# Placement and operands of the filler matmuls that keep TensorE busy during the recurrent layer

A Trainium2 kernel in raw Bass, reviewed for correctness before it was run.

## The reference

~~~python
import numpy as np
import jax
import jax.numpy as jnp
def _softmax(x, axis=-1):
    return jax.nn.softmax(x, axis=axis)
def _gelu(x):
    return jax.nn.gelu(x, approximate=True)
def _silu(x):
    return jax.nn.silu(x)
def _sigmoid(x):
    return jax.nn.sigmoid(x)
def _layernorm(x, axis=-1, eps=1e-05):
    m = jnp.mean(x, axis=axis, keepdims=True)
    v = jnp.var(x, axis=axis, keepdims=True)
    return (x - m) / jnp.sqrt(v + eps)
def _scatter_add(tgt, idx, src, axis=0):
    return tgt.at[idx].add(src)
def _segment_sum(src, seg, n):
    return jax.ops.segment_sum(src, seg, n)
kernel_name = 'mk_cond_resid_d2_seqx_r4_c0d4d3'
def setup_inputs(seed: int=0):
    np.random.seed(seed)
    _w = jnp.asarray
    def _rec_inputs():
        import jax
        import jax.numpy as jnp
        _rk = jax.random.key(seed)
        x = -0.0003929 + 0.9999 * jax.random.normal(jax.random.fold_in(_rk, 1), (64, 64, 256), jnp.float32)
        _lenS = 64 - jax.random.randint(jax.random.fold_in(_rk, 7), (64,), 0, max(1, 64 // 4) + 1, jnp.int32)
        _lenS2 = 64 - jax.random.randint(jax.random.fold_in(_rk, 8), (64,), 0, max(1, 64 // 4) + 1, jnp.int32)
        cond_1024 = 0.00782532 + 1.00527 * jax.random.normal(jax.random.fold_in(_rk, 11), (64, 256), jnp.float32)
        return (x, cond_1024)
    x, cond_1024 = _rec_inputs()
    def _L0_cond_setup():
        import jax, jax.numpy as jnp
        import numpy as np
        EPS = 1e-08
        key = jax.random.key(seed)
        ks = jax.random.split(key, 8)
        B, S, D, H = (8, 512, 256, 256)
        scale = 1.0 / np.sqrt(D)
        return {'input_seq': jax.random.normal(ks[0], (B, S, D), dtype=jnp.float32), 'initial_hidden': jax.random.normal(ks[1], (B, H), dtype=jnp.float32), 'W_f': jax.random.normal(ks[2], (H, D), dtype=jnp.float32) * scale, 'b_f': jnp.zeros((H,), dtype=jnp.float32), 'W_i': jax.random.normal(ks[3], (H, D), dtype=jnp.float32) * scale, 'b_i': jnp.zeros((H,), dtype=jnp.float32), 'W_h': jax.random.normal(ks[4], (H, D), dtype=jnp.float32) * scale, 'b_h': jnp.zeros((H,), dtype=jnp.float32)}
    _L0_cond_all = _L0_cond_setup()
    _L0_cond_in = {k: v for k, v in _L0_cond_all.items() if k in ('W_f', 'b_f', 'W_i', 'b_i', 'W_h', 'b_h')}
    del _L0_cond_all
    def _L1_cond_setup():
        import jax, jax.numpy as jnp
        import numpy as np
        N, T, D, H = (128, 128, 256, 256)
        key = jax.random.key(seed)
        k1, k2, k3, k4 = jax.random.split(key, 4)
        x = jax.random.normal(k1, (N, T, D), dtype=jnp.float32)
        h0 = jax.random.normal(k2, (N, H), dtype=jnp.float32)
        Wx = jax.random.normal(k3, (D, H), dtype=jnp.float32) / np.sqrt(D)
        Wh = jax.random.normal(k4, (H, H), dtype=jnp.float32) / np.sqrt(H)
        b = jnp.zeros((H,), dtype=jnp.float32)
        return {'x': x, 'h0': h0, 'Wx': Wx, 'Wh': Wh, 'b': b}
    _L1_cond_all = _L1_cond_setup()
    _L1_cond_in = {k: v for k, v in _L1_cond_all.items() if k in ('Wx', 'Wh', 'b')}
    del _L1_cond_all
    return {'x': x, 'cond_1024': cond_1024, 'L0_cond_W_f': _L0_cond_in['W_f'], 'L0_cond_b_f': _L0_cond_in['b_f'], 'L0_cond_W_i': _L0_cond_in['W_i'], 'L0_cond_b_i': _L0_cond_in['b_i'], 'L0_cond_W_h': _L0_cond_in['W_h'], 'L0_cond_b_h': _L0_cond_in['b_h'], 'L1_cond_Wx': _L1_cond_in['Wx'], 'L1_cond_Wh': _L1_cond_in['Wh'], 'L1_cond_b': _L1_cond_in['b']}
def reference(x, cond_1024, L0_cond_W_f, L0_cond_b_f, L0_cond_W_i, L0_cond_b_i, L0_cond_W_h, L0_cond_b_h, L1_cond_Wx, L1_cond_Wh, L1_cond_b):
    import jax
    import jax.numpy as jnp
    def _L0_cond_ref(input_seq, initial_hidden, W_f, b_f, W_i, b_i, W_h, b_h):
        import jax, jax.numpy as jnp
        import numpy as np
        EPS = 1e-08
        forget_gate = jax.nn.sigmoid(jnp.einsum('bsd,hd->bsh', input_seq, W_f) + b_f)
        input_gate = jax.nn.sigmoid(jnp.einsum('bsd,hd->bsh', input_seq, W_i) + b_i)
        gate_sum = forget_gate + input_gate + EPS
        forget_norm = forget_gate / gate_sum
        input_norm = input_gate / gate_sum
        candidate = jnp.einsum('bsd,hd->bsh', input_seq, W_h) + b_h
        new_info = input_norm * candidate
        log_ret = jnp.log(forget_norm + EPS)
        log_cumprod = jnp.cumsum(log_ret, axis=1)
        B, _, H = log_cumprod.shape
        padded = jnp.concatenate([jnp.zeros((B, 1, H), dtype=log_cumprod.dtype), log_cumprod], axis=1)
        scaling = jnp.exp(log_cumprod[:, -1:, :] - padded[:, :-1, :])
        hidden = jnp.cumsum(scaling * new_info, axis=1)
        hidden = hidden + jnp.exp(log_cumprod) * initial_hidden[:, None, :]
        return hidden
    def _L1_cond_ref(x, h0, Wx, Wh, b):
        import jax, jax.numpy as jnp
        import numpy as np
        N, T, D, H = (128, 128, 256, 256)
        xp = jnp.einsum('ntd,dh->nth', x, Wx) + b
        def step(prev_h, xp_t):
            next_h = jnp.tanh(xp_t + prev_h @ Wh)
            return (next_h, next_h)
        _, h = jax.lax.scan(step, h0, jnp.swapaxes(xp, 0, 1))
        return jnp.swapaxes(h, 0, 1)
    x = x + _L0_cond_ref(x, cond_1024, L0_cond_W_f, L0_cond_b_f, L0_cond_W_i, L0_cond_b_i, L0_cond_W_h, L0_cond_b_h)
    x = x + _L1_cond_ref(x, cond_1024, L1_cond_Wx, L1_cond_Wh, L1_cond_b)
    return x
_drawn_inputs = setup_inputs
def setup_inputs(seed=0):
    import zlib
    import numpy as np
    out = dict(_drawn_inputs(seed))
    spreads = {'L0_cond_b_f': (0.0, 0.8),
     'L0_cond_b_i': (0.0, 0.8),
     'L0_cond_b_h': (0.0, 0.8),
     'L1_cond_b': (0.0, 0.1)}
    factors = {}
    for name, (base, spread) in spreads.items():
        noise = np.random.default_rng([zlib.crc32(name.encode()), seed]).standard_normal(out[name].shape)
        drawn = base * np.exp(spread * noise) if base else spread * noise
        out[name] = jnp.asarray(drawn.astype(out[name].dtype))
    for name, factor in factors.items():
        out[name] = (out[name] * factor).astype(out[name].dtype)
    return out
~~~

## The kernel before

This version passed the check below.

~~~python
from contextlib import ExitStack
import concourse.bass as bass
from concourse import mybir
F32 = mybir.dt.float32
F32R = mybir.dt.float32r
BF16 = mybir.dt.bfloat16
ALU = mybir.AluOpType
ACT = mybir.ActivationFunctionType
P = 128
B = 64
S = 64
D = 256
HALVES = D // P
T = 8
NCH = S // T
COLS = T * B
RING = 4
SUF = 3
EPS = 1e-8
WARM_UP = 9
def build(nc, x, cond, w_f, b_f, w_i, b_i, w_h, b_h, wx, wh, b_x, out):
    with ExitStack() as ctx:
        def sb(name, shape, dt=F32):
            return ctx.enter_context(nc.sbuf_tensor(name, shape, dt))
        def sem(name):
            return ctx.enter_context(nc.semaphore(name))
        x_rows = sb("x_rows", [P, 2, T // 2 * D])
        o_rows = x_rows
        d_first = x_rows[:, 0, :].rearrange("p (a c) -> p a c", a=2)
        x_hi = sb("x_hi", [P, NCH, HALVES, COLS], F32R)
        x_lo = sb("x_lo", [P, NCH, HALVES, COLS], F32R)
        r_d = sb("r_d", [P, NCH + 1, HALVES, COLS])
        q_s = sb("q_s", [P, NCH, HALVES, COLS])
        den = sb("den", [P, RING, HALVES, COLS])
        suf = sb("suf", [P, SUF, HALVES, COLS])
        h_t = sb("h_t", [P, 2, HALVES, COLS])
        w_rows = h_t[:, :, :, :].rearrange("p n a c -> p (n a c)")[:, 0:3 * HALVES * D]\
            .rearrange("p (g a d) -> p g a d", g=3, a=HALVES)
        wt_hi = sb("wt_hi", [P, 3, HALVES, D], F32R)
        wt_lo = sb("wt_lo", [P, 3, HALVES, D], F32R)
        wx_f = sb("wx_f", [P, HALVES, D])
        wx_hi = sb("wx_hi", [P, HALVES, D], F32R)
        wx_lo = sb("wx_lo", [P, HALVES, D], F32R)
        wh_f = sb("wh_f", [P, HALVES, D])
        cond_rows = sb("cond_rows", [B, D])
        bias = sb("bias", [P, 3, HALVES])
        bx_rows = sb("bx_rows", [3, D])
        bx_rest = sb("bx_rest", [3, D])
        bx_part = sb("bx_part", [3, D], BF16)
        bx_part2 = sb("bx_part2", [3, D], BF16)
        bx_3 = sb("bx_3", [3, D], BF16)
        ones = sb("ones", [3, COLS], BF16)
        ident = sb("ident", [P, P])
        eps_col = sb("eps_col", [P, 1])
        first = sb("first", [P, 1])
        ps = ctx.enter_context(nc.psum_tensor("ps", [P, 8, COLS], F32))
        XT, CAND = 4, 6
        WT, H0T, WARM = (0, 6, 7), 3, 2
        x_landed = [sem(f"x_landed{q}") for q in range(2)]
        w_landed = [sem(f"w_landed{g}") for g in range(3)]
        cond_landed = sem("cond_landed")
        wx_landed = sem("wx_landed")
        wh_landed = sem("wh_landed")
        bias_landed = sem("bias_landed")
        bx_landed = sem("bx_landed")
        zeroed = sem("zeroed")
        ident_ready = sem("ident_ready")
        wt_in_psum = sem("wt_in_psum")
        wt_hi_ready = sem("wt_hi_ready")
        wt_lo_ready = sem("wt_lo_ready")
        h0_ready = sem("h0_ready")
        bx_step = sem("bx_step")
        bx_ready = sem("bx_ready")
        xt_in_psum = sem("xt_in_psum")
        x_hi_ready = sem("x_hi_ready")
        x_lo_ready = sem("x_lo_ready")
        gate_in_psum = sem("gate_in_psum")
        gate_ready = sem("gate_ready")
        den_ready = sem("den_ready")
        ln_ready = sem("ln_ready")
        inv_ready = sem("inv_ready")
        u_ready = sem("u_ready")
        u_first_ready = sem("u_first_ready")
        r_ready = sem("r_ready")
        r_last_ready = sem("r_last_ready")
        ones_ready = sem("ones_ready")
        suf_steps = sem("suf_steps")
        i_inv_ready = sem("i_inv_ready")
        i_inv_second_ready = sem("i_inv_second_ready")
        q_ready = sem("q_ready")
        q_last_ready = sem("q_last_ready")
        cand_in_psum = sem("cand_in_psum")
        w_ready = [sem(f"w_ready{a}") for a in range(HALVES)]
        w_first_ready = sem("w_first_ready")
        w_second_ready = sem("w_second_ready")
        cand_moved = sem("cand_moved")
        w_moved_ready = sem("w_moved_ready")
        s_steps = sem("s_steps")
        d_steps = sem("d_steps")
        x_sum_ready = sem("x_sum_ready")
        xd_ready = sem("xd_ready")
        x1_ready = sem("x1_ready")
        x1_hi_ready = sem("x1_hi_ready")
        x1_lo_ready = sem("x1_lo_ready")
        z_in_psum = sem("z_in_psum")
        h_ready = sem("h_ready")
        o_ready = sem("o_ready")
        o_in_psum = sem("o_in_psum")
        o_rows_ready = sem("o_rows_ready")
        o_last_ready = sem("o_last_ready")
        o_last_in_psum = sem("o_last_in_psum")
        o_last_rows_ready = sem("o_last_rows_ready")
        o_stored = [sem(f"o_stored{q}") for q in range(2)]
        def chunk_rows(tensor, c):
            return tensor[:, c * T:(c + 1) * T, :].rearrange("b (j k) d -> j b (k d)", j=2)
        def cols(t, n=1):
            return slice(t * B, (t + n) * B)
        def half_cols(th):
            return cols(th * T // 2, T // 2)
        def d_of(c):
            return d_first if c == 0 else r_d[:, c + 1]
        def last_out_psum(k):
            at = k % 2 * D if k < 2 else 0
            return ps[:, 4 * (NCH % 2) + (2, 2, 3, 0)[k], at:at + D]
        def chunk_of(n):
            return NCH - 1 - n
        CAND_ORDER = [7, 6, 5, 0, 4, 3, 1, 2]
        CAND_BANK = [CAND, CAND, CAND, XT, 0, 2, CAND, 0]
        EARLY_AFTER = {2: 0, 4: 1, 6: 2}
        EARLY = len(EARLY_AFTER)
        def split_after(c):
            if c == 0:
                return {1: (0, 1), 5: (1, 0), 6: (1, 1)}
            if c == 1:
                return {4: (2, 0), 5: (2, 1)}
            if c == 2:
                return {0: (3, 0), 1: (3, 1), 6: (4, 0), 7: (4, 1)}
            return {5: (c + 2, 0), 6: (c + 2, 1)} if c + 2 < NCH else {}
        OUT_STEPS = [(), (5, 6), (2, 3), (4, 5)]
        TRANSPOSES = [[0] * 16,
                      [0] * 9 + [2] * 4 + [0] * 3,
                      [0] * 3 + [2] * 4 + [0] * 9,
                      [0] * 7 + [2] * 4 + [0] * 5]
        PIECES = [[0] * 16,
                  [0] * 13 + [9, 6, 9],
                  [0] * 7 + [3] * 6 + [2] * 3,
                  [0] + [2] * 6 + [0] * 4 + [3, 2, 3, 2, 2]]
        MOVED = {4: x_rows[:, 1, :].rearrange("p (a c) -> p a c", a=2), 3: h_t[:, 1], 2: den[:, RING - 1]}
        MOVED_ORDER = [4, 3, 2]
        USED_ORDER = [3, 2, 4]
        block = ctx.enter_context(nc.Block())
        @block.sync
        def _(sp):
            def load_x(n):
                for j in range(2):
                    sp.dma_start(x_rows[j * B:(j + 1) * B, n % 2, :], chunk_rows(x, chunk_of(n))[j])\
                        .then_inc(x_landed[n % 2], 16)
            load_x(0)
            for g, w in enumerate((w_f, w_i)):
                sp.dma_start(w_rows[:, g, :, :], w.rearrange("(a p) d -> p a d", p=P)).then_inc(w_landed[g], 16)
            load_x(1)
            sp.dma_start(w_rows[:, 2, :, :], w_h.rearrange("(a p) d -> p a d", p=P)).then_inc(w_landed[2], 16)
            sp.dma_start(cond_rows[:, :], cond).then_inc(cond_landed, 16)
            sp.dma_start(wx_f[:, :, :], wx.rearrange("(a p) d -> p a d", p=P)).then_inc(wx_landed, 16)
            sp.dma_start(wh_f[:, :, :], wh.rearrange("(a p) d -> p a d", p=P)).then_inc(wh_landed, 16)
            for n in range(2, NCH):
                sp.wait_ge(xt_in_psum, n - 1)
                load_x(n)
            for c in range(NCH - 1):
                sp.wait_ge(o_rows_ready, 2 * c + 2)
                for j in range(2):
                    sp.dma_start(chunk_rows(out, c)[j], o_rows[j * B:(j + 1) * B, c % 2, :])\
                        .then_inc(o_stored[c % 2], 16)
            sp.wait_ge(o_rows_ready, 2 * NCH - 1)
            for k, part in ((1, slice(0, 3 * D)), (2, slice(3 * D, 4 * D))):
                sp.wait_ge(o_last_rows_ready, k)
                for j in range(2):
                    sp.dma_start(chunk_rows(out, NCH - 1)[j][:, part],
                                 o_rows[j * B:(j + 1) * B, (NCH - 1) % 2, part]).then_inc(o_stored[1], 16)
            sp.wait_ge(o_stored[0], 32 * (NCH // 2))
            sp.wait_ge(o_stored[1], 32 * (NCH // 2 + 1))
        @block.gpsimd
        def _(pool):
            nc.gpsimd.memset(ident[:, :], 0.0).then_inc(zeroed, 1)
            pool.wait_ge(zeroed, 1)
            nc.gpsimd.affine_select(out=ident[:, :], in_=ident[:, :], compare_op=ALU.not_equal, fill=1.0,
                                    base=0, pattern=[[-1, P]], channel_multiplier=1).then_inc(ident_ready, 1)
            def i_by_den(n):
                pool.wait_ge(inv_ready, n + 1)
                nc.gpsimd.tensor_tensor(q_s[:, chunk_of(n)], q_s[:, chunk_of(n)], den[:, n % RING], ALU.mult)\
                    .then_inc(i_inv_ready, 1)
            def q_chunk(n):
                pool.wait_ge(i_inv_ready, n + 1)
                pool.wait_ge(suf_steps, HALVES * T * (n + 1))
                nc.gpsimd.tensor_tensor(q_s[:, chunk_of(n)], q_s[:, chunk_of(n)], suf[:, n % SUF], ALU.mult)\
                    .then_inc(q_ready, 1)
            def x_sum(c):
                pool.wait_ge(x_lo_ready, NCH)
                if c >= RING:
                    pool.wait_ge(o_ready, 2 * (c - RING) + 2)
                else:
                    if c < 2:
                        pool.wait_ge(i_inv_ready, NCH - RING + c + 1)
                    elif c == 2:
                        pool.wait_ge(i_inv_second_ready, 1)
                    else:
                        pool.wait_ge(i_inv_ready, NCH - 1)
                    if c < RING - 1:
                        pool.wait_ge(u_ready, NCH - RING + c + 1)
                    else:
                        pool.wait_ge(u_first_ready, 1)
                if c == RING - 1:
                    pool.wait_ge(w_moved_ready, USED_ORDER.index(2) + 1)
                nc.gpsimd.tensor_tensor(den[:, c % RING], x_hi[:, c].bitcast(F32), x_lo[:, c].bitcast(F32),
                                        ALU.add).then_inc(x_sum_ready, 1)
            def d_half(c, th):
                for t in range(th * T // 2, (th + 1) * T // 2):
                    if c or t:
                        pool.wait_ge(d_steps, T * c + t)
                    before = d_of(c)[:, :, cols(t - 1)] if t else d_of(c - 1)[:, :, cols(T - 1)]
                    nc.gpsimd.tensor_tensor(d_of(c)[:, :, cols(t)], d_of(c)[:, :, cols(t)], before, ALU.mult)\
                        .then_inc(d_steps, 1)
                pool.wait_ge(x_sum_ready, c + 1)
                pool.wait_ge(d_steps, T * c + (th + 1) * T // 2)
                nc.gpsimd.tensor_tensor(den[:, c % RING, :, half_cols(th)], den[:, c % RING, :, half_cols(th)],
                                        d_of(c)[:, :, half_cols(th)], ALU.add).then_inc(xd_ready, 1)
            def plus_eps(n):
                c = chunk_of(n)
                pool.wait_ge(suf_steps, HALVES * T * (n + 1))
                nc.gpsimd.tensor_scalar(r_d[:, c + 1], r_d[:, c + 1], 1.0, EPS, ALU.mult, ALU.add).then_inc(r_ready, 1)
            i_by_den(0)
            for n in range(NCH - 3):
                i_by_den(n + 1)
                q_chunk(n)
                plus_eps(n)
            x_sum(0)
            pool.wait_ge(inv_ready, NCH)
            nc.gpsimd.tensor_tensor(r_d[:, 1], r_d[:, 1], den[:, (NCH - 1) % RING], ALU.mult).then_inc(u_first_ready, 1)
            i_by_den(NCH - 1)
            pool.wait_ge(r_last_ready, 1)
            pool.wait_ge(h0_ready, 2)
            d_half(0, 0)
            d_half(0, 1)
            x_sum(1)
            pool.wait_ge(r_last_ready, 3)
            d_half(1, 0)
            d_half(1, 1)
            pool.wait_ge(r_ready, NCH - 3)
            for c in range(2, NCH):
                x_sum(c)
                d_half(c, 0)
                d_half(c, 1)
        @block.scalar
        def _(act):
            act.wait_ge(ones_ready, 1)
            nc.scalar.activation(first[:, :], first[:, :], ACT.Sigmoid)
            with nc.allow_non_contiguous_dma(reason="bias vectors of 1 KB"):
                for g, b in enumerate((b_f, b_i, b_h)):
                    act.dma_start(bias[:, g, :], b.rearrange("(a p) -> p a", p=P)).then_inc(bias_landed, 16)
            for j in range(3):
                act.dma_start(bx_rows[j:j + 1, :], b_x.rearrange("(a n) -> a n", a=1)).then_inc(bx_landed, 16)
            def split_x(n):
                act.wait_ge(xt_in_psum, n + 1)
                nc.scalar.activation(x_hi[:, chunk_of(n)], ps[:, XT:XT + 2], ACT.Copy).then_inc(x_hi_ready, 1)
            def split_w(g):
                act.wait_ge(wt_in_psum, g + 1)
                nc.scalar.activation(wt_hi[:, g], ps[:, WT[g]].rearrange("p (a h) -> p a h", a=HALVES), ACT.Copy)\
                    .then_inc(wt_hi_ready, 1)
            def sigmoids(n):
                c = chunk_of(n)
                for g in range(2):
                    for a in range(HALVES):
                        act.wait_ge(gate_in_psum, 4 * n + 2 * g + a + 1)
                        to = (r_d[:, c + 1, a], q_s[:, c, a])[g]
                        nc.scalar.activation(to, ps[:, 2 * g + a], ACT.Sigmoid, bias=bias[:, g, a:a + 1])\
                            .then_inc(gate_ready, 1)
            def inverses(n):
                nc.scalar.preload_act_table_set("natural_log_exp_and_others")
                for k in range(n, n + 2):
                    act.wait_ge(den_ready, k + 1)
                    nc.scalar.activation(den[:, k % RING], den[:, k % RING], ACT.Ln).then_inc(ln_ready, 1)
                    if k == n and n + 3 < NCH:
                        split_x(n + 3)
                for k in range(n, n + 2):
                    act.wait_ge(ln_ready, k + 1)
                    nc.scalar.activation(den[:, k % RING], den[:, k % RING], ACT.Exp, scale=-1.0)\
                        .then_inc(inv_ready, 1)
            split_w(0)
            split_x(0)
            split_w(1)
            split_w(2)
            act.wait_ge(wt_in_psum, 4)
            for a in range(HALVES):
                nc.scalar.activation(r_d[:, 0, a, cols(T - 1)], ps[:, H0T, cols(a)], ACT.Copy).then_inc(h0_ready, 1)
            act.wait_ge(wx_landed, 16)
            nc.scalar.activation(wx_hi[:, :, :], wx_f[:, :, :], ACT.Copy).then_inc(wt_hi_ready, 1)
            act.wait_ge(bias_landed, 48)
            split_x(1)
            for n in range(0, NCH, 2):
                sigmoids(n)
                if n + 2 < NCH:
                    split_x(n + 2)
                sigmoids(n + 1)
                inverses(n)
            def tanh(c, t):
                if c >= 2 and t == 0:
                    act.wait_ge(o_ready, 2 * (c - 1))
                if c == 1 and t == 0:
                    act.wait_ge(w_moved_ready, USED_ORDER.index(3) + 1)
                for a in range(HALVES):
                    act.wait_ge(z_in_psum, HALVES * (T * c + t) + a + 1)
                    nc.scalar.activation(h_t[:, c % 2, a, cols(t)],
                                         ps[:, 4 * (c % 2) + 2 * a + t % 2, cols(t // 2)], ACT.Tanh)\
                        .then_inc(h_ready, 1)
            def split_x1(c, th):
                act.wait_ge(x1_ready, 2 * c + th + 1)
                nc.scalar.activation(x_hi[:, c, :, half_cols(th)], den[:, c % RING, :, half_cols(th)], ACT.Copy)\
                    .then_inc(x1_hi_ready, 1)
            def out_rows(c, part):
                act.wait_ge(o_in_psum, T // 2 * c + 2 * part + 2)
                if c == 1 and part == 0:
                    act.wait_ge(w_moved_ready, USED_ORDER.index(4) + 1)
                if c >= 2 and part == 0:
                    act.wait_ge(o_stored[c % 2], 32 * (c // 2))
                nc.scalar.activation(o_rows[:, c % 2, 2 * part * D:2 * (part + 1) * D],
                                     ps[:, 4 * (c % 2) + part], ACT.Copy).then_inc(o_rows_ready, 1)
            def move_candidate(c):
                for a in range(HALVES):
                    m = CAND_ORDER.index(c)
                    act.wait_ge(cand_in_psum, 2 * m + a + 1)
                    nc.scalar.activation(MOVED[c][:, a], ps[:, CAND_BANK[m] + a], ACT.Identity,
                                         bias=bias[:, 2, a:a + 1]).then_inc(cand_moved, 1)
            def plus_eps(c):
                if c:
                    act.wait_ge(suf_steps, HALVES * T * (NCH - c))
                else:
                    act.wait_ge(u_first_ready, 1)
                nc.scalar.activation(d_of(c), r_d[:, c + 1], ACT.Identity, bias=eps_col[:, 0:1])\
                    .then_inc(r_last_ready, 1)
            nc.scalar.preload_act_table_set("sigmoid_and_others")
            act.wait_ge(xt_in_psum, NCH)
            move_candidate(4)
            move_candidate(3)
            plus_eps(0)
            plus_eps(2)
            plus_eps(1)
            act.wait_ge(i_inv_ready, NCH - 1)
            act.wait_ge(u_first_ready, 1)
            move_candidate(2)
            split_x1(0, 0)
            for c in range(NCH):
                for t in range(T):
                    tanh(c, t)
                    if t in split_after(c):
                        split_x1(*split_after(c)[t])
                    if t in OUT_STEPS[min(c, 3)]:
                        out_rows(c - 1, OUT_STEPS[min(c, 3)].index(t))
            act.wait_ge(o_last_in_psum, 2)
            act.wait_ge(o_stored[(NCH - 1) % 2], 32 * ((NCH - 1) // 2))
            nc.scalar.activation(o_rows[:, (NCH - 1) % 2, 0:2 * D].rearrange("p (k d) -> p k d", k=2),
                                 ps[:, 4 * (NCH % 2) + 2].rearrange("p (k d) -> p k d", k=2), ACT.Copy)\
                .then_inc(o_rows_ready, 1)
        @block.vector
        def _(dve):
            def chunk_split(n):
                dve.wait_ge(x_hi_ready, n + 1)
                c = chunk_of(n)
                nc.vector.tensor_tensor(x_lo[:, c], ps[:, XT:XT + 2], x_hi[:, c].bitcast(F32), ALU.subtract)\
                    .then_inc(x_lo_ready, 1)
            def weight_split(g):
                dve.wait_ge(wt_hi_ready, g + 1)
                nc.vector.tensor_tensor(wt_lo[:, g], ps[:, WT[g]].rearrange("p (a h) -> p a h", a=HALVES),
                                        wt_hi[:, g].bitcast(F32), ALU.subtract).then_inc(wt_lo_ready, 1)
            def denominator(n):
                c = chunk_of(n)
                dve.wait_ge(gate_ready, 4 * n + 4)
                if n >= RING:
                    dve.wait_ge(i_inv_ready, n - RING + 1)
                nc.vector.scalar_tensor_tensor(den[:, n % RING], r_d[:, c + 1], EPS, q_s[:, c], ALU.add, ALU.add)\
                    .then_inc(den_ready, 1)
            def ratio(n):
                c = chunk_of(n)
                dve.wait_ge(inv_ready, n + 1)
                nc.vector.tensor_tensor(r_d[:, c + 1], r_d[:, c + 1], den[:, n % RING], ALU.mult).then_inc(u_ready, 1)
                dve.wait_ge(u_ready, n + 1)
            def suffix(n, t):
                c = chunk_of(n)
                k = T - 1 - t
                if n >= SUF and k == 0:
                    dve.wait_ge(q_ready, n - SUF + 1)
                for a in range(HALVES):
                    if n or k:
                        dve.wait_ge(suf_steps, HALVES * (T * n + k - 1) + a + 1)
                    after = suf[:, n % SUF, a, cols(t + 1)] if t < T - 1 else suf[:, (n - 1) % SUF, a, cols(0)]
                    nc.vector.scalar_tensor_tensor(suf[:, n % SUF, a, cols(t)], r_d[:, c + 1, a, cols(t)], EPS, after,
                                                   ALU.add, ALU.mult).then_inc(suf_steps, 1)
            def weighted(m, a):
                dve.wait_ge(cand_in_psum, 2 * m + a + 1)
                c = CAND_ORDER[m]
                if c >= 2:
                    dve.wait_ge(q_ready, NCH - c)
                else:
                    dve.wait_ge(q_last_ready, 3)
                ready = w_ready[a] if c >= 2 else w_second_ready
                nc.vector.scalar_tensor_tensor(q_s[:, c, a], ps[:, CAND_BANK[m] + a], bias[:, 2, a:a + 1], q_s[:, c, a],
                                               ALU.add, ALU.mult).then_inc(ready, 1)
            def weighted_first(th):
                dve.wait_ge(q_last_ready, 1 + th)
                for a in range(HALVES):
                    dve.wait_ge(cand_in_psum, 2 * CAND_ORDER.index(0) + a + 1)
                    nc.vector.scalar_tensor_tensor(q_s[:, 0, a, half_cols(th)],
                                                   ps[:, CAND_BANK[CAND_ORDER.index(0)] + a, half_cols(th)],
                                                   bias[:, 2, a:a + 1], q_s[:, 0, a, half_cols(th)],
                                                   ALU.add, ALU.mult).then_inc(w_first_ready, 1)
            def moved_product(c):
                dve.wait_ge(cand_moved, 2 * MOVED_ORDER.index(c) + 2)
                if c == 2:
                    dve.wait_ge(q_last_ready, 4)
                else:
                    dve.wait_ge(q_ready, NCH - c)
                nc.vector.tensor_tensor(q_s[:, c], q_s[:, c], MOVED[c], ALU.mult).then_inc(w_moved_ready, 1)
                dve.wait_ge(w_moved_ready, USED_ORDER.index(c) + 1)
            def i_by_den_second():
                dve.wait_ge(inv_ready, NCH - 1)
                nc.vector.tensor_tensor(q_s[:, 1], q_s[:, 1], den[:, chunk_of(1) % RING], ALU.mult)\
                    .then_inc(i_inv_second_ready, 1)
            def q_last(c, th=None):
                at = half_cols(th) if th is not None else slice(0, COLS)
                if c == 1:
                    dve.wait_ge(i_inv_second_ready, 1)
                else:
                    dve.wait_ge(i_inv_ready, NCH - 1 if c == 0 else NCH - c)
                dve.wait_ge(suf_steps, HALVES * T * NCH)
                nc.vector.tensor_tensor(q_s[:, c, :, at], q_s[:, c, :, at], suf[:, chunk_of(c) % SUF, :, at], ALU.mult)\
                    .then_inc(q_last_ready, 1)
            def prefix(c, t):
                if c == 0 and t == 0:
                    return
                for a in range(HALVES):
                    if c or t > 1:
                        dve.wait_ge(s_steps, HALVES * (T * c + t - 2) + a + 1)
                    before = q_s[:, c, a, cols(t - 1)] if t else q_s[:, c - 1, a, cols(T - 1)]
                    now = q_s[:, c, a, cols(t)]
                    nc.vector.tensor_tensor(now, now, before, ALU.add).then_inc(s_steps, 1)
            def first_layer(c, th):
                dve.wait_ge(s_steps, HALVES * (T * c + (th + 1) * T // 2 - 1))
                dve.wait_ge(xd_ready, 2 * c + th + 1)
                nc.vector.tensor_tensor(den[:, c % RING, :, half_cols(th)], den[:, c % RING, :, half_cols(th)],
                                        q_s[:, c, :, half_cols(th)], ALU.add).then_inc(x1_ready, 1)
            def x1_rest(c, th):
                dve.wait_ge(x1_hi_ready, 2 * c + th + 1)
                nc.vector.tensor_tensor(x_lo[:, c, :, half_cols(th)], den[:, c % RING, :, half_cols(th)],
                                        x_hi[:, c, :, half_cols(th)].bitcast(F32), ALU.subtract)\
                    .then_inc(x1_lo_ready, 1)
            def out_sum(c, th):
                dve.wait_ge(h_ready, HALVES * (T * c + (th + 1) * T // 2))
                if c >= 2 and th == 0:
                    dve.wait_ge(o_in_psum, T // 2 * (c - 1))
                to = suf[:, c % 2].rearrange("p a (k j b) -> p j a k b", j=2, k=T // 2)[:, th]
                x1 = den[:, c % RING, :, half_cols(th)].rearrange("p a (k b) -> p a k b", b=B)
                h = h_t[:, c % 2, :, half_cols(th)].rearrange("p a (k b) -> p a k b", b=B)
                nc.vector.tensor_tensor(to, x1, h, ALU.add).then_inc(o_ready, 1)
            def out_sum_last(k):
                c, t = NCH - 1, T // 2 + k
                dve.wait_ge(h_ready, HALVES * (T * c + t + 1))
                nc.vector.tensor_tensor(suf[:, c % 2, :, cols(2 * k + 1)], den[:, c % RING, :, cols(t)],
                                        h_t[:, c % 2, :, cols(t)], ALU.add).then_inc(o_last_ready, 1)
            nc.vector.memset(first[:, :], 0.0).then_inc(ones_ready, 1)
            nc.vector.memset(eps_col[:, :], EPS).then_inc(ones_ready, 1)
            nc.vector.memset(ones[:, :], 1.0).then_inc(ones_ready, 1)
            nc.vector.memset(suf[:, SUF - 1, :, cols(0)], 1.0).then_inc(ones_ready, 1)
            weight_split(0)
            chunk_split(0)
            weight_split(1)
            weight_split(2)
            dve.wait_ge(ones_ready, 4)
            def product(m):
                for a in range(HALVES):
                    weighted(m, a)
            def suffixes(n):
                for t in range(T - 1, -1, -1):
                    suffix(n, t)
            chunk_split(1)
            dve.wait_ge(wt_hi_ready, 4)
            nc.vector.tensor_tensor(wx_lo[:, :, :], wx_f[:, :, :], wx_hi[:, :, :].bitcast(F32), ALU.subtract)\
                .then_inc(wt_lo_ready, 1)
            steps = [0]
            def bx(ins):
                steps[0] += 1
                ins.then_inc(bx_step, 1)
                dve.wait_ge(bx_step, steps[0])
            dve.wait_ge(bx_landed, 48)
            dve.wait_ge(ident_ready, 1)
            bx(nc.vector.tensor_copy(bx_part[:, :], bx_rows[:, :]))
            bx(nc.vector.tensor_scalar(bx_3[:, :], bx_part[:, :], ident[0:3, 0:1], None, ALU.mult))
            rest = bx_rows
            for j in (1, 2):
                bx(nc.vector.tensor_tensor(bx_rest[:, :], rest[:, :], bx_part[:, :], ALU.subtract))
                bx(nc.vector.tensor_copy(bx_part[:, :], bx_rest[:, :]))
                bx(nc.vector.tensor_scalar(bx_part2[:, :], bx_part[:, :], ident[0:3, j:j + 1], None, ALU.mult))
                bx(nc.vector.tensor_tensor(bx_3[:, :], bx_3[:, :], bx_part2[:, :], ALU.add))
                rest = bx_rest
            nc.vector.tensor_copy(bx_part[:, :], bx_3[:, :]).then_inc(bx_ready, 1)
            for n in range(0, NCH, 2):
                if n:
                    ratio(n - 2)
                denominator(n)
                if n + 2 < NCH:
                    chunk_split(n + 2)
                if n:
                    suffixes(n - 2)
                if n >= 4:
                    product(n // 2 - 1)
                denominator(n + 1)
                if n + 3 < NCH:
                    chunk_split(n + 3)
                if n == 2:
                    product(0)
                if n:
                    ratio(n - 1)
                    suffixes(n - 1)
            ratio(NCH - 2)
            suffixes(NCH - 2)
            dve.wait_ge(u_first_ready, 1)
            suffixes(NCH - 1)
            for th in range(2):
                q_last(0, th)
                weighted_first(th)
                for t in range(th * T // 2, (th + 1) * T // 2):
                    if t == 1 or t == T // 2:
                        dve.wait_ge(w_first_ready, 2 * th + 2)
                    prefix(0, t)
                first_layer(0, th)
                if th == 1:
                    i_by_den_second()
                x1_rest(0, th)
            q_last(1)
            product(CAND_ORDER.index(1))
            dve.wait_ge(w_second_ready, 2)
            for t in range(T):
                prefix(1, t)
            for th in range(2):
                first_layer(1, th)
            for th in range(2):
                x1_rest(1, th)
            moved_product(3)
            q_last(2)
            moved_product(2)
            for c in range(NCH):
                if c > 1:
                    out_sum(c - 1, 1)
                if c in (1, 2):
                    for th in range(2):
                        x1_rest(c + 1, th)
                if c + 2 < NCH:
                    for t in range(T):
                        prefix(c + 2, t)
                    for th in range(2):
                        first_layer(c + 2, th)
                out_sum(c, 0)
                if c == 0:
                    out_sum(0, 1)
                    moved_product(4)
                if c >= 2 and c + 2 < NCH:
                    for th in range(2):
                        x1_rest(c + 2, th)
            for k in range(T // 2):
                out_sum_last(k)
            dve.wait_ge(o_stored[(NCH - 1) % 2], 32 * ((NCH - 1) // 2))
            for k in (2, 3):
                dve.wait_ge(o_last_in_psum, k + 1)
                nc.vector.tensor_copy(o_rows[:, (NCH - 1) % 2, k * D:(k + 1) * D], last_out_psum(k))\
                    .then_inc(o_last_rows_ready, 1)
        @block.tensor
        def _(pe):
            def transpose_w(g):
                pe.wait_ge(w_landed[g], 16)
                for dk in range(HALVES):
                    for a in range(HALVES):
                        last = nc.tensor.transpose(ps[:, WT[g], dk * D + a * P:dk * D + (a + 1) * P],
                                                   w_rows[:, g, a, dk * P:(dk + 1) * P], ident[:, :])
                last.then_inc(wt_in_psum, 1)
            def transpose_x(n):
                pe.wait_ge(x_landed[n % 2], 32 * (n // 2 + 1))
                if n:
                    pe.wait_ge(x_lo_ready, n)
                for k in range(T // 2):
                    for dk in range(HALVES):
                        to = ps[:, XT + dk].rearrange("p (j k b) -> p k j b", j=2, k=T // 2)[:, k]
                        last = nc.tensor.transpose(to, x_rows[:, n % 2, k * D + dk * P:k * D + (dk + 1) * P],
                                                   ident[:, :])
                last.then_inc(xt_in_psum, 1)
            def split_products(to, w_hi, w_lo, c, dk, a, at, start=False, stop=False):
                rows = slice(a * P, (a + 1) * P)
                for n, (w, v) in enumerate(((w_lo, x_hi), (w_hi, x_lo), (w_hi, x_hi))):
                    last = nc.tensor.matmul(to, w[:, dk, rows], at(v[:, c, dk]), start=start and n == 0,
                                            stop=stop and n == 2, skip_group_check=True)
                return last
            def all_cols(v):
                return v
            def gates(n):
                pe.wait_ge(x_hi_ready, n + 1)
                pe.wait_ge(x_lo_ready, n + 1)
                for g in range(2):
                    if n == 0:
                        pe.wait_ge(wt_lo_ready, g + 1)
                    if n == 0 and g == 1:
                        pe.wait_ge(h0_ready, 2)
                    for a in range(HALVES):
                        if n:
                            pe.wait_ge(gate_ready, 4 * (n - 1) + 2 * g + a + 1)
                        for dk in range(HALVES):
                            last = split_products(ps[:, 2 * g + a], wt_hi[:, g], wt_lo[:, g], chunk_of(n), dk, a,
                                                  all_cols, dk == 0, dk == 1)
                        last.then_inc(gate_in_psum, 1)
            def candidate(m):
                if m == 0:
                    pe.wait_ge(wt_lo_ready, 3)
                if m > EARLY:
                    pe.wait_ge(gate_ready, 4 * NCH)
                before = max((k for k in range(m) if CAND_BANK[k] == CAND_BANK[m]), default=None)
                for a in range(HALVES):
                    if before is not None:
                        if CAND_ORDER[before] in MOVED:
                            pe.wait_ge(cand_moved, 2 * MOVED_ORDER.index(CAND_ORDER[before]) + a + 1)
                        else:
                            pe.wait_ge(w_ready[a], before + 1)
                    for dk in range(HALVES):
                        last = split_products(ps[:, CAND_BANK[m] + a], wt_hi[:, 2], wt_lo[:, 2], CAND_ORDER[m], dk, a,
                                              all_cols, dk == 0, dk == 1)
                    last.then_inc(cand_in_psum, 1)
            pe.wait_ge(ident_ready, 1)
            for _ in range(WARM_UP):
                nc.tensor.matmul(ps[:, WARM, 0:P], ident[:, :], ident[:, :], start=True, stop=True,
                                 skip_group_check=True)
            transpose_w(0)
            transpose_x(0)
            transpose_w(1)
            transpose_w(2)
            pe.wait_ge(cond_landed, 16)
            for a in range(HALVES):
                last = nc.tensor.transpose(ps[:, H0T, cols(a)], cond_rows[:, a * P:(a + 1) * P], ident[0:B, 0:B])
            last.then_inc(wt_in_psum, 1)
            for n in range(NCH):
                if n + 1 < NCH:
                    transpose_x(n + 1)
                gates(n)
                if n in EARLY_AFTER:
                    candidate(EARLY_AFTER[n])
            for m in range(EARLY, NCH):
                candidate(m)
            def project_bias(c, bank, n, first=True):
                a = bank // 2
                nc.tensor.matmul(ps[:, 4 * (c % 2) + bank, n], bx_part[:, a * P:(a + 1) * P], ones[:, 0:n.stop - n.start],
                                 start=first, stop=False, skip_group_check=True)
            def project_product(c, bank, part, pair, steps):
                a, par = bank // 2, bank % 2
                w, v = ((wx_lo, x_hi), (wx_hi, x_hi), (wx_hi, x_lo))[pair]
                moving = v[:, c, part].rearrange("p (s r b) -> p r s b", r=2, b=B)[:, par, steps]
                nc.tensor.matmul(ps[:, 4 * (c % 2) + bank, steps.start * B:steps.stop * B],
                                 w[:, part, a * P:(a + 1) * P], moving, start=False, stop=False, skip_group_check=True)
            def project(c, i):
                bank, part, pair = (2, 3, 0, 1)[i // 6], i // 3 % 2, i % 3
                if i % 6 == 0:
                    project_bias(c, bank, cols(0, T // 2))
                project_product(c, bank, part, pair, slice(0, T // 2))
            def project_bank(c, bank, pairs, steps, first=True):
                if 0 in pairs:
                    project_bias(c, bank, slice(steps.start * B, steps.stop * B), first)
                for part in range(HALVES):
                    for pair in pairs:
                        project_product(c, bank, part, pair, steps)
            def step_part(c, t, dk, a):
                if c or t:
                    before = h_t[:, (c - (t == 0)) % 2, dk, cols((t - 1) % T)]
                else:
                    before = r_d[:, 0, dk, cols(T - 1)]
                return nc.tensor.matmul(ps[:, 4 * (c % 2) + 2 * a + t % 2, cols(t // 2)],
                                        wh_f[:, dk, a * P:(a + 1) * P], before, start=False, stop=dk == 1,
                                        skip_group_check=True)
            def transpose_out(c, i):
                k, a = i // HALVES, i % HALVES
                if i == 0:
                    pe.wait_ge(o_ready, 2 * c + 2)
                at = k % 2 * D + a * P
                last = nc.tensor.transpose(ps[:, 4 * (c % 2) + k // 2, at:at + P],
                                           suf[:, c % 2, a, k * P:(k + 1) * P], ident[:, :])
                if a == HALVES - 1:
                    last.then_inc(o_in_psum, 1)
            def keep_warm(bank, count, n, at=0, start=True):
                for _ in range(count):
                    nc.tensor.matmul(ps[:, bank, at:at + n], wt_hi[:, 0, 0, 0:P], x_hi[:, NCH - 1, 0, 0:n],
                                     start=start, stop=True, skip_group_check=True)
            def transpose_last(k):
                if k == 0:
                    pe.wait_ge(o_ready, 2 * (NCH - 1) + 1)
                    pe.wait_ge(o_rows_ready, 2 * (NCH - 1))
                pe.wait_ge(o_last_ready, k + 1)
                for a in range(HALVES):
                    last = nc.tensor.transpose(last_out_psum(k)[:, a * P:(a + 1) * P],
                                               suf[:, (NCH - 1) % 2, a, k * P:(k + 1) * P], ident[:, :])
                last.then_inc(o_last_in_psum, 1)
            def between(c, slot):
                if c == 0:
                    if slot in (3, 11, 13):
                        keep_warm(1 - slot // 2 % 2, 2, P, at=D, start=False)
                    if slot in (0, 1):
                        project_bank(0, 1 + 2 * slot, (0, 1, 2), first_half)
                    for bank in {5: (1,), 7: (0, 2), 9: (3,)}.get(slot, ()):
                        pe.wait_ge(x1_lo_ready, 2)
                        project_bank(0, bank, (0, 1, 2), second_half, False)
                    if slot == 15:
                        pe.wait_ge(w_first_ready, 4)
                        pe.wait_ge(w_second_ready, 2)
                        pe.wait_ge(x1_hi_ready, 4)
                        for bank in (0, 2):
                            project_bank(1, bank, (0, 1), slice(0, T // 2))
                        pe.wait_ge(x1_lo_ready, 4)
                        for bank in (0, 2):
                            project_bank(1, bank, (2,), slice(0, T // 2))
                if c == 1 and slot in (0, 1):
                    project_bank(1, 1 + 2 * slot, (0, 1, 2), slice(0, T // 2))
                kind = min(c, 3)
                transposes, pieces = TRANSPOSES[kind], PIECES[kind] if c + 1 < NCH else [0] * 2 * T
                idle = not transposes[slot] and not pieces[slot] and slot % 2 and slot < 2 * T - 2
                if c > 1 and idle or c == 1 and idle and slot > 1:
                    keep_warm(4 * ((c + 1) % 2) + 3, 2, P)
                if c == NCH - 1 and slot in (14, 15):
                    transpose_last(slot - 14)
                done = sum(transposes[:slot])
                for i in range(done, done + transposes[slot]):
                    transpose_out(c - 1, i)
                done = sum(pieces[:slot])
                for i in range(done, done + pieces[slot]):
                    if i == 0:
                        pe.wait_ge(x1_lo_ready, 2 * (c + 1) + 2)
                    if i in (12, 18):
                        pe.wait_ge(o_rows_ready, 2 * (c - 1) + i // 6 - 1)
                    project(c + 1, i)
            pe.wait_ge(cand_moved, 4)
            for k in range(T * (NCH - 2) + 1, T * NCH + 1):
                pe.wait_ge(suf_steps, HALVES * k)
                keep_warm(2, 2, COLS)
            for done, count in ((q_last_ready, 1), (w_first_ready, 2), (s_steps, 2), (s_steps, 4), (x1_ready, 1),
                                (x1_hi_ready, 1)):
                pe.wait_ge(done, count)
                keep_warm(2, 2, COLS)
            pe.wait_ge(cand_moved, 2 * len(MOVED))
            pe.wait_ge(wt_lo_ready, 4)
            pe.wait_ge(bx_ready, 1)
            pe.wait_ge(wh_landed, 16)
            first_half, second_half = slice(0, T // 4), slice(T // 4, T // 2)
            pe.wait_ge(x1_hi_ready, 1)
            for bank in (0, 2):
                project_bank(0, bank, (0, 1), first_half)
            pe.wait_ge(x1_lo_ready, 1)
            for bank in (0, 2):
                project_bank(0, bank, (2,), first_half)
            for c in range(NCH):
                for t in range(T):
                    if c or t:
                        pe.wait_ge(h_ready, HALVES * (T * c + t) - 1)
                    step_part(c, t, 0, 0)
                    step_part(c, t, 0, 1)
                    between(c, 2 * t)
                    if c or t:
                        pe.wait_ge(h_ready, HALVES * (T * c + t))
                    step_part(c, t, 1, 0).then_inc(z_in_psum, 1)
                    step_part(c, t, 1, 1).then_inc(z_in_psum, 1)
                    between(c, 2 * t + 1)
            transpose_last(2)
            transpose_last(3)
_INS = ['x', 'cond_1024', 'L0_cond_W_f', 'L0_cond_b_f', 'L0_cond_W_i', 'L0_cond_b_i', 'L0_cond_W_h', 'L0_cond_b_h',
        'L1_cond_Wx', 'L1_cond_Wh', 'L1_cond_b']
def kernel(**inputs):
    import numpy as np
    import concourse.bacc as bacc
    from concourse.bass_utils import run_bass_kernel_spmd
    nc = bacc.Bacc("TRN2", target_bir_lowering=False, num_devices=1)
    arrays, args = {}, []
    for name in _INS:
        a = np.ascontiguousarray(inputs[name])
        arrays[f"in_{name}"] = a
        args.append(nc.dram_tensor(f"in_{name}", a.shape, mybir.dt.from_np(a.dtype), kind="ExternalInput").ap())
    out = nc.dram_tensor("out_x", (B, S, D), F32, kind="ExternalOutput").ap()
    build(nc, *args, out)
    result = run_bass_kernel_spmd(nc, [arrays], core_ids=[0])
    return result.results[0]["out_x"]
~~~

## The change

The recurrence makes TensorE wait for every tanh, and an idle array drops to its slower clock. The change replaces fillers scattered over hand-picked slots with one uniform filler per step: a 256-column float32r matmul issued just before TensorE waits for the previous step's state. It writes the spare upper half of a PSUM bank with `start=False`, so the projections and partial sums in the lower half stay intact. Both filler operands now come from `wt_hi`, which stays constant once the weights are loaded, instead of from `x_hi`, which the first layer's output later overwrites.

~~~diff
--- before.py
+++ after.py
@@ -688,9 +688,10 @@
                 if a == HALVES - 1:
                     last.then_inc(o_in_psum, 1)
             def keep_warm(bank, count, n, at=0, start=True):
                 for _ in range(count):
-                    nc.tensor.matmul(ps[:, bank, at:at + n], wt_hi[:, 0, 0, 0:P], x_hi[:, NCH - 1, 0, 0:n],
+                    nc.tensor.matmul(ps[:, bank, at:at + n], wt_hi[:, 0, 0, 0:P],
+                                     wt_hi[:, 1].rearrange("p a d -> p (a d)")[:, 0:n],
                                      start=start, stop=True, skip_group_check=True)
             def transpose_last(k):
                 if k == 0:
                     pe.wait_ge(o_ready, 2 * (NCH - 1) + 1)
@@ -701,10 +702,8 @@
                                                suf[:, (NCH - 1) % 2, a, k * P:(k + 1) * P], ident[:, :])
                 last.then_inc(o_last_in_psum, 1)
             def between(c, slot):
                 if c == 0:
-                    if slot in (3, 11, 13):
-                        keep_warm(1 - slot // 2 % 2, 2, P, at=D, start=False)
                     if slot in (0, 1):
                         project_bank(0, 1 + 2 * slot, (0, 1, 2), first_half)
                     for bank in {5: (1,), 7: (0, 2), 9: (3,)}.get(slot, ()):
                         pe.wait_ge(x1_lo_ready, 2)
@@ -721,11 +720,8 @@
                 if c == 1 and slot in (0, 1):
                     project_bank(1, 1 + 2 * slot, (0, 1, 2), slice(0, T // 2))
                 kind = min(c, 3)
                 transposes, pieces = TRANSPOSES[kind], PIECES[kind] if c + 1 < NCH else [0] * 2 * T
-                idle = not transposes[slot] and not pieces[slot] and slot % 2 and slot < 2 * T - 2
-                if c > 1 and idle or c == 1 and idle and slot > 1:
-                    keep_warm(4 * ((c + 1) % 2) + 3, 2, P)
                 if c == NCH - 1 and slot in (14, 15):
                     transpose_last(slot - 14)
                 done = sum(transposes[:slot])
                 for i in range(done, done + transposes[slot]):
@@ -758,8 +754,9 @@
                 project_bank(0, bank, (2,), first_half)
             for c in range(NCH):
                 for t in range(T):
                     if c or t:
+                        keep_warm(4 * (c % 2) + 2 + t % 2, 1, D, at=D, start=False)
                         pe.wait_ge(h_ready, HALVES * (T * c + t) - 1)
                     step_part(c, t, 0, 0)
                     step_part(c, t, 0, 1)
                     between(c, 2 * t)
~~~

## The check

The check is the build for the chip, then a run in the instruction-level simulator with its race detector on. The run must end, and the outputs must be finite and agree with the reference within bounds. The ways it can end:

A. it passes
B. a data race: two accesses to the same memory (SBUF, PSUM or DRAM) that nothing orders, a PSUM bank conflict among them
C. a semaphore race: a wait that different increments can meet, or an increment or clear that is not ordered with a wait and can change what the wait sees
D. deadlock or hang: instructions wait on each other for ever, whether the build finds the cycle, the simulator stops, or the run times out
E. NaN or inf turns up in an output or on the way
F. wrong values: finite, but they differ from the reference by more than the check allows
G. a read of memory that was never written or still holds another tile's data, or an access out of bounds
H. the build refuses the kernel: no space, an operand or instruction that the hardware rules do not allow, or a check of the builder such as low-precision accumulation
I. the chip stops the program with an error

## The review, before the run

**PSUM columns.** The new call writes bank `4 * (c % 2) + 2 + t % 2`, columns 256:512.
- A chunk's sums use `cols(t // 2)`, at most columns 0:256. The projections cover `slice(0, T // 2)`, the same 256 columns.
- `transpose_out` fills whole banks, but only banks 0 and 1 of a group (`k // 2`).
- `last_out_psum` uses columns 256:512 of bank 2 in group 0. It is written during c=7 and after, when the filler is in banks 6 and 7.

No live data shares bytes with the filler.

**Bank conflicts with ScalarE.** This is the place that deserves the least trust, because the filler is issued before the `h_ready` wait.
- At step t, ScalarE may still be in `tanh(c, t-1)`, which reads banks `(t-1)%2` and `2+(t-1)%2` of the group. The filler's bank has the other parity.
- The last reader of the filler's bank is tanh t-2. TensorE passed `h_ready >= 2*(8c+t-1)` inside step t-1, and that count includes both halves of tanh t-2.
- At t=0, the tanh still running belongs to chunk c-1, in the other group of four banks.
- `out_rows(c-1, …)` reads banks 0 and 1 of that other group.

**First uses of the banks.**
- c=0, t=1 writes bank 3. Its last foreign reader was `move_candidate(3)`, covered by `pe.wait_ge(cand_moved, 4)`.
- c=0, t=2 writes bank 2. Tanh 0 is finished by the `h_ready >= 2` wait in step 1.
- c=1 writes banks 6 and 7. VectorE read chunk 1's candidate there, and slot 15 of c=0 waits `w_second_ready` 2.
- For c≥2, both banks were last read by the tanh of chunk c-2, which finished a chunk earlier.

**Written bits.** By the Trainium skill's "PSUM — Partial Sum Buffer" page, a `first_mm` matmul clears the bits of the whole bank, while a matmul without it sets only its own columns.
- The filler has `start=False`, so it clears nothing. This matters at c=0: the second-half projections of banks 2 and 3 (slots 7 and 9, `first=False`) need clear bits in columns 128:256, and the filler sets bits only in 256:512.
- Each bank's `project_bias(..., first=True)` precedes its first filler. Bank 3 is projected in slot 1 before t=1, bank 6 in slot 15 of c=0, and bank 7 in slot 1 of c=1 before t=1.
- For later chunks, each `PIECES` row used sums to 24, so all four banks are projected before the chunk starts.
- The first filler of a chunk therefore overwrites, and at most three more accumulate in that bank. The values stay finite and nothing reads them.

**Operands.**
- `wt_hi[:, 1].rearrange("p a d -> p (a d)")` is a contiguous [128, 512] view, so n=512 (pre-loop calls) and n=256 both fit.
- Both operands are float32r, start at partition 0, and were rounded by `split_w`. `gates` already reads the same tensors.
- `wt_hi[:, 0]` and `wt_hi[:, 1]` are ordered by `wt_lo_ready`, which VectorE raises only after waiting on `wt_hi_ready`. Nothing writes them later. This also removes the old read of `x_hi[:, NCH - 1]`, which `split_x1(7, …)` overwrites.
- Output is 256 fp32 at offset 256, ending exactly at the 2 KiB bank limit.

**Removed fillers.** They carried no increments. The `start=True` ones cleared bank 3 of the other group, which `project_bias` (after the fillers of chunks 1 and 2) or `transpose_last(2)` (after those of chunk 7) clears again by itself. Nothing read their output. `kind` and `first_half` are still defined where they are used.

**Semaphores and deadlock.** No wait or increment changes. The 63 new matmuls only lengthen TensorE's in-order stream, so no cycle can form.

**Numerics.** No matmul that feeds an output changes its operands, order or flags.

**Pre-loop fillers.** They still write bank 2 with `start=True` after `cand_moved >= 4`. The first projection of bank 2 follows them and starts afresh.

Chances: A 93%, B 3%, C 0.5%, D 0.5%, E 0.5%, F 1%, G 0.5%, H 0.8%, I 0.2%.
Forecast: A.

## The result

The version passed the check. It also gave the right result on a Trainium2 chip.

## An earlier try

An earlier version of this change failed with a data race:

~~~text
PsumBankConflict: PSUM bank conflict (core 0): Activation READ(ps) and the earlier PE WRITE(ps) both use PSUM bank 2, partitions 0-31, and nothing orders them: the earlier instruction is PE instruction #452 and engine Activation is only synchronized with PE instructions through #444. Two engines may not access one 2048-byte PSUM bank within the same 32-partition quadrant at the same time, reads included and whether or not their bytes overlap (here partitions 0-127 on PE and 0-127 on Activation): the bank is one single-ported RAM per partition and the hardware does not arbitrate. On trn2 the NEFF runs to completion and NRT reports TRAINIUM_NC_ERROR_TYPE_PSUM_COLLISION (NRT_EXEC_COMPLETED_WITH_ERR, code 1004), a colliding read can return corrupted data and a colliding Activation or DVE write is mostly dropped; measured for every pairing of a PE write, an Activation read or write and a DVE read or write in one block, clean across quadrants and across banks. Order the two with a semaphore wait, or put them on different banks. (neuron-cc's scheduler fences such pairs, in a pass concourse does not run; Tile serializes the accesses to each PSUM bank.)
[cut]
~~~

From that version to this one:

~~~diff
--- before.py
+++ after.py
@@ -689,7 +689,8 @@
                     last.then_inc(o_in_psum, 1)
             def keep_warm(bank, count, n, at=0, start=True):
                 for _ in range(count):
-                    nc.tensor.matmul(ps[:, bank, at:at + n], wt_hi[:, 0, 0, 0:P], x_hi[:, NCH - 1, 0, 0:n],
+                    nc.tensor.matmul(ps[:, bank, at:at + n], wt_hi[:, 0, 0, 0:P],
+                                     wt_hi[:, 1].rearrange("p a d -> p (a d)")[:, 0:n],
                                      start=start, stop=True, skip_group_check=True)
             def transpose_last(k):
                 if k == 0:
@@ -754,7 +755,7 @@
             for c in range(NCH):
                 for t in range(T):
                     if c or t:
-                        keep_warm(4 * (c % 2) + 2 + (t + 1) % 2, 1, D, at=D, start=False)
+                        keep_warm(4 * (c % 2) + 2 + t % 2, 1, D, at=D, start=False)
                         pe.wait_ge(h_ready, HALVES * (T * c + t) - 1)
                     step_part(c, t, 0, 0)
                     step_part(c, t, 0, 1)
~~~

## Which parts matter

Each of these was run through the same check:

- the change without its part at lines 692 to 692 (from `nc.tensor.matmul(ps[:, bank, at:at + n], wt_hi[:, 0, 0, 0:P], x_hi[:, `) of the kernel before: failed with a data race ("RaceCondition: Single-core race (core 0) / WRITE(x_hi) without proper synchronization with prior op READ(x_hi) which is PE instruction #903, but this WRITE is only synchronized with PE instructions through #898. / Prior Instruction I-2785 :  PE Matmult out=[dt.float32@ps_set+3328:[[4096, 128], [1, 256]]] in=[dt.float32r@x_hi_set+7168:[[8192, 128], [1, 256]], dt.float32r@wt_hi_set:[[1536, 128], [1, 128]]] start_tensor_calc=False stop_tensor_calc=True tile_size=(128, 128) tile_position=(0, 0) ")
- the change without its part at lines 705 to 706 (from `if slot in (3, 11, 13):`) of the kernel before: passed the check
- the change without its part at lines 762 to 762 (from `pe.wait_ge(h_ready, HALVES * (T * c + t) - 1)`) of the kernel before: passed the check

## Why

The riskiest place is the bank the new filler writes, because the filler is issued before the wait on `h_ready`:

`keep_warm(4 * (c % 2) + 2 + t % 2, 1, D, at=D, start=False)`

At that point ScalarE may still be in tanh t-1, which reads `ps[:, 4 * (c % 2) + 2 * a + t % 2, ...]` with its own t. For a=1 that is bank 2 + (t-1)%2 of the group, so the filler's bank has the other parity. The last reader of the filler's bank is tanh t-2. TensorE passed `pe.wait_ge(h_ready, HALVES * (T * c + t))` one step earlier, at t-1, and the count 2*(8c+t-1) includes both halves of tanh t-2. At t=0 the running tanh belongs to the other group of four banks.

The earlier try shows the slip. It had `(t + 1) % 2`, exactly the parity of tanh t-1, and failed with a PSUM bank conflict between an Activation read and a PE write in bank 2. The filler used columns 256:512 and the tanh columns below 256, but disjoint bytes did not help: the message says "whether or not their bytes overlap".

The second risky place is the moving operand. With the final bank but `x_hi[:, NCH - 1, 0, 0:n]` kept, the run failed on WRITE(x_hi). The printed operands can be placed. The read starts at element 7168 = 7*1024, which is chunk 7. The output at 3328 = 6*512 + 256 is bank 6, so c is odd and t even. The write that overlaps columns 0:256 of chunk 7 is `split_x1(7, 0)`, which `split_after(5)` puts after tanh(5, 5).

That tanh waits on `z_in_psum` from step (5, 5), and the filler of step (5, 6) comes later in TensorE's order. It is in bank 6, and nothing orders it with the write. By code reading, the kernel before was safe: its fillers ran in chunks 0, 1, 2 and 7 and before the loop, none in chunk 5. One filler at every step but the first created the hazard, and reading `wt_hi[:, 1]`, which nothing writes after `split_w(1)`, removes it.

The earlier try carried both faults. Its message, as far as it is printed, names only the bank conflict, and the run without the operand change shows that the bank fix alone was not enough.

The numbers hold for two reasons:
- `at=D` keeps the filler in columns 256:512, while projections and steps use columns 0:256. With `at=0` it would add onto the sums (not run).
- `start=False` clears no written bits. With `start=True` the filler would clear the bits of the whole bank, and the next `step_part` in that bank, which has `start=False`, would overwrite the projected input instead of adding to it (not run). The Trainium skill's page "PSUM — Partial Sum Buffer" states this clearing rule.

First uses of the banks are closed by waits that were already there. Banks 2 and 3 have `pe.wait_ge(cand_moved, 4)`. Banks 6 and 7 have `pe.wait_ge(w_second_ready, 2)` in slot 15 of chunk 0.

Two parts are not needed for the check. It passed with the fillers of slots 3, 11 and 13 left in place, and it passed without the new filler call. No run is shown with only the `idle` fillers kept, nor with a different flag or column offset. No timing is shown, so whether the array stays at the higher clock is not settled.

## On a chip

This version also gave the right result on a Trainium2 chip, so for its values little is left open. A simulator pass does not show that the fillers keep TensorE at the faster clock; the Trainium skill's page "TensorE: Matmul & The Clock Gate" ties that clock to sustained activity, and no timing of this kernel is shown.

## The review in hindsight

The forecast was right. The deciding step was the parity count: "The filler's bank has the other parity" together with "The last reader of the filler's bank is tanh t-2", closed by the `h_ready` count of the step before. The earlier try failed in the place the review trusted least, with the parity turned round.

There is one real gap. On the operand the review says "This also removes the old read of `x_hi[:, NCH - 1]`, which `split_x1(7, …)` overwrites", as a side benefit. It did not ask whether the new placement would have raced with the old operand. The run without that part shows that it does. Setting `split_after(5)` beside the filler of step (5, 6) would have shown that the operand swap is a necessary half of the change.

## What to carry to other kernels

When a filler or warm-up instruction is added or moved, recheck both what it writes and what it reads against the work of other engines that nothing orders with it. For PSUM, compare whole banks with every access of another engine still in flight, since disjoint columns of one bank still conflict on the same partitions. For operands, prefer data whose write a wait already covers and that nothing writes again: a read whose result is never used still races with a later write that nothing orders after it.
